# A change to a kernel

A Trainium2 kernel in Tile. Each change is traced through the code before it is run; then its result is given, and at the end why.

## The inputs

From the reference program:

~~~python
kernel_name = 'mk_gps_d2_gnn_r8_e1eda8'
~~~

The reference program's inputs, by name, type and shape:

~~~text
x: float32 [1250, 512]
src: int32 [20000]
dst: int32 [20000]
L0_gnn_W_self: float32 [512, 512]
L0_gnn_W_neigh: float32 [512, 512]
L0_gnn_bias: float32 [512]
L0_gnn_gamma: float32 [512]
L0_gnn_beta: float32 [512]
L0_mix_w: float32 [256, 512]
L0_mix_Wkqv: float32 [512, 1536]
L0_mix_bkqv: float32 [1536]
L0_mix_Wo: float32 [512, 512]
L0_mix_bo: float32 [512]
L0_mix_W1: float32 [512, 512]
L0_mix_b1: float32 [512]
L0_mix_W2: float32 [512, 512]
L0_mix_b2: float32 [512]
L0_mix_g1: float32 [512]
L0_mix_be1: float32 [512]
L0_mix_g2: float32 [512]
L0_mix_be2: float32 [512]
L0_ffn_r_w1: float32 [512, 128]
L0_ffn_r_b1: float32 [128]
L0_ffn_r_w2: float32 [128, 3]
L0_ffn_r_b2: float32 [3]
L0_ffn_wq0: float32 [512, 512]
L0_ffn_wk0: float32 [512, 512]
L0_ffn_wv0: float32 [512, 512]
L0_ffn_wo0: float32 [512, 512]
L0_ffn_wq1: float32 [512, 512]
L0_ffn_wk1: float32 [512, 256]
L0_ffn_wv1: float32 [512, 256]
L0_ffn_wo1: float32 [512, 512]
L0_ffn_wq2: float32 [512, 512]
L0_ffn_wk2: float32 [512, 64]
L0_ffn_wv2: float32 [512, 64]
L0_ffn_wo2: float32 [512, 512]
L1_gnn_eps: float32 []
L1_gnn_W1: float32 [512, 1024]
L1_gnn_b1: float32 [1024]
L1_gnn_g1: float32 [1024]
L1_gnn_be1: float32 [1024]
L1_gnn_W2: float32 [1024, 512]
L1_gnn_b2: float32 [512]
L1_gnn_g2: float32 [512]
L1_gnn_be2: float32 [512]
L1_mix_W_in: float32 [512, 512]
L1_mix_b_in: float32 [512]
L1_mix_Wq: float32 [64, 32]
L1_mix_Wk: float32 [64, 32]
L1_mix_Wv: float32 [64, 64]
L1_mix_W_out: float32 [512, 512]
L1_mix_b_out: float32 [512]
L1_ffn_W_router: float32 [512, 32]
L1_ffn_b_router: float32 [32]
L1_ffn_W_up: float32 [8, 512, 1365]
L1_ffn_b_up: float32 [8, 1365]
L1_ffn_W_down: float32 [32, 1365, 512]
L1_ffn_b_down: float32 [32, 512]
~~~

## The kernel

This version passes the check below. Parts that the changes do not touch are left out, as marked.

~~~python
from contextlib import ExitStack
import concourse.bass as bass
import concourse.tile as tile
from concourse import mybir
from concourse.masks import make_identity
from concourse._compat import with_exitstack
F32 = mybir.dt.float32
BF16 = mybir.dt.bfloat16
I16 = mybir.dt.int16
I32 = mybir.dt.int32
U32 = mybir.dt.uint32
AF = mybir.ActivationFunctionType
ALU = mybir.AluOpType
AX = mybir.AxisListType
PSUM = bass.MemoryType.PSUM
DRAM = bass.MemoryType.DRAM
N = 1250
E = 20000
D = 512
P = 128
TP = 125
NT = N // TP
EC = E // TP
ND = D // P
HEADS = 8
DH = 64
FM = 256
NE = 32
NG = 8
CAP = N // NE
FF = 1365
NF = 11
FT = FF - (NF - 1) * P
SL = 32
CH = EC // NT
SLACK = 3
HN = N // 2
PACK = 4096
CHUNKS = [range(max(0, CH * t - SLACK), min(EC, CH * (t + 1) + SLACK)) for t in range(NT)]
TILES = [[t for t in range(NT) if c in CHUNKS[t]] for c in range(EC)]
assert max(len(c) for c in CHUNKS) * TP < PACK
BLOCKS = [(0, 4), (4, 4), (8, 2)]
VEC = {}
# ... lines 44 to 49 left out
NVEC = sum(w for _, w in VEC.values())
ROWS = {n: i for i, n in enumerate(("gnn_bias", "gnn_gamma", "gnn_beta", "mix_bv", "mix_bo", "mix_b2"))}
@with_exitstack
def kernel_body(ctx: ExitStack, tc: tile.TileContext, t, out):
    nc = tc.nc
    cons = ctx.enter_context(tc.tile_pool(name="cons", bufs=1))
    small = ctx.enter_context(tc.tile_pool(name="small", bufs=4))
    resp = ctx.enter_context(tc.tile_pool(name="resp", bufs=1))
    dramp = ctx.enter_context(tc.tile_pool(name="dramp", bufs=1, space=DRAM))
    w8 = tc.alloc_tile_pool(name="w8", bufs=4)
    xr = resp.tile([TP, NT, D], F32, name="xr")
    for i in range(NT):
        nc.gpsimd.dma_start(xr[:, i, :], t["x"][i * TP:(i + 1) * TP, :])
    early = tc.alloc_tile_pool(name="early", bufs=1)
    ident = cons.tile([P, P], F32, name="ident")
    make_identity(nc, ident)
    ones = cons.tile([P, P], F32, name="ones")
    nc.vector.memset(ones, 1.0)
    neghalf = early.tile([P, FM], F32, name="neghalf")
    nc.vector.memset(neghalf, -0.5)
    eps5 = cons.tile([P, 1], F32, name="eps5")
    nc.vector.memset(eps5, 1e-5)
    iota = early.tile([P, N + 3], I16, name="iota")
    nc.gpsimd.iota(iota, pattern=[[1, N + 3]], base=0, channel_multiplier=0, allow_small_or_imprecise_dtypes=True)
    vec = cons.tile([P, NVEC], F32, name="vec")
    nc.sync.dma_start(vec, t["vec"])
    misc = cons.tile([P, 36], F32, name="misc")
    nc.sync.dma_start(misc, t["misc"].to_broadcast([P, 36]))
    edges = early.tile([TP, 2, EC], F32, name="edges")
    smod = early.tile([TP, EC], F32, name="smod")
    sval = early.tile([TP, EC], F32, name="sval")
    near = early.tile([1, 1], I32, name="near")
    wr = cons.tile([P, ND, NE], F32, name="wr")
    nc.sync.dma_start(wr, t["W_router"].rearrange("(k p) n -> p k n", p=P))
    def v_(name, c, p=P):
        a = VEC[name][0] + c
        return vec[:p, a:a + 1]
    def load_w(ap, name):
        w = w8.tile([P, ND, D], F32, name=name, tag="w8")
        nc.sync.dma_start(w, ap.rearrange("(k p) n -> p k n", p=P))
        return w
    def row(pool, name, tag="row"):
        r = pool.tile([TP, D], F32, name=name, tag=tag)
        nc.sync.dma_start(r, t["rows"][ROWS[name]:ROWS[name] + 1, :].to_broadcast([TP, D]))
        return r
    def stats(src, tiles):
        mv = small.tile([TP, NT, 2], F32, name="mv")
        rs = small.tile([TP, NT], F32, name="rs")
        a, b = tiles[0], tiles[-1] + 1
        for i in tiles:
            st = small.tile([TP, 6], F32, name="st")
            nc.vector.bn_stats(st, src(i))
            nc.vector.bn_aggr(mv[:, i, :], st)
        nc.scalar.activation(rs[:, a:b], mv[:, a:b, 1], AF.Sqrt, bias=eps5[:TP])
        nc.vector.reciprocal(rs[:, a:b], rs[:, a:b])
        return mv, rs
    def norm(dst, src, mv, rs, i):
        nc.vector.tensor_scalar(dst, src, mv[:, i, 0:1], rs[:, i:i + 1], ALU.subtract, ALU.mult)
    def to_T(psum, src, tiles, put):
        for c in range(ND):
            ps = psum.tile([P, 512], F32, name="ps_t", tag="mm")
            for j, i in enumerate(tiles):
                nc.tensor.transpose(ps[:, j * TP:(j + 1) * TP], src(i)[:, c * P:(c + 1) * P], ident[:TP, :TP])
            put(c, ps[:, :len(tiles) * TP])
    def mm_T(psum, w, xT, nk, m, width, put):
        ps = psum.tile([P, 512], F32, name="ps_f", tag="mm")
        for k in range(nk):
            nc.tensor.matmul(ps[:, :width], w(k)[:, m * P:(m + 1) * P], xT(k), start=k == 0, stop=k == nk - 1)
        put(ps[:, :width])
    def mm_N(psum, terms, put, width=D):
        ps = psum.tile([TP, 512], F32, name="ps_n", tag="mm")
        for k, (a, b) in enumerate(terms):
            nc.tensor.matmul(ps[:, :width], a, b, start=k == 0, stop=k == len(terms) - 1)
        put(ps[:, :width])
    def tiles_of(b):
        return list(range(b[0], b[0] + b[1]))
    def span(b):
        return slice(b[0] * TP, (b[0] + b[1]) * TP)
    with ExitStack() as l0:
        bigp = l0.enter_context(tc.tile_pool(name="l0big", bufs=1))
        xn = bigp.tile([TP, NT, D], F32, name="xn")
        mv, rs = stats(lambda i: xr[:, i, :], range(NT))
        for i in range(NT):
            norm(xn[:, i, :], xr[:, i, :], mv, rs, i)
        with tc.tile_pool(name="ed", bufs=1) as ed, tc.tile_pool(name="edps", bufs=1, space=PSUM) as edps:
            eidx = ed.tile([EC // 2, 2, 2, TP], I32, name="eidx")
            for j, n in enumerate(("src", "dst")):
                nc.gpsimd.dma_start(eidx[:, j, :, :], t[n].rearrange("(h c e) -> c h e", h=2, e=TP))
            eflt = ed.tile([EC // 2, 4, TP], F32, name="eflt")
            nc.vector.tensor_copy(eflt, eidx.rearrange("c j h e -> c (j h) e"))
            ps = edps.tile([P, 4, EC // 2], F32, name="ps_e")
# ... lines 141 to 146 left out
            step = ed.tile([TP, 11, CH], F32, name="step")
            nc.gpsimd.iota(step, pattern=[[TP, 11], [0, CH]], base=0, channel_multiplier=0, allow_small_or_imprecise_dtypes=True)
            step = step.rearrange("p a b -> p (a b)")
            over = ed.tile([TP, EC], F32, name="over")
# ... lines 151 to 153 left out
            under = ed.tile([TP, EC], F32, name="under")
# ... lines 155 to 158 left out
            bad = small.tile([TP, 1], F32, name="bad")
            nc.vector.tensor_reduce(bad, over, AX.X, ALU.add)
            ps = edps.tile([P, 512], F32, name="ps_b")
            nc.tensor.matmul(ps[:1, 0:1], bad, ones[:TP, 0:1], start=True, stop=True)
            nc.vector.tensor_scalar(near, ps[:1, 0:1], 0.0, None, ALU.is_equal)
        with ExitStack() as mx:
            big = mx.enter_context(tc.tile_pool(name="mxbig", bufs=1))
            blk = mx.enter_context(tc.tile_pool(name="mxblk", bufs=2))
            psum = mx.enter_context(tc.tile_pool(name="mxps", bufs=8, space=PSUM))
            wk = load_w(t["mix_Wkqv"][:, 0:D], "wk")
            wT = big.tile([P, ND, FM], F32, name="wT")
# ... lines 170 to 176 left out
            x2T = big.tile([P, ND, N], F32, name="x2T")
            mv2, rs2 = stats(lambda i: xn[:, i, :], range(NT))
            for b in BLOCKS:
                x2 = blk.tile([TP, 4, D], F32, name="x2")
                for i in tiles_of(b):
                    norm(x2[:, i - b[0], :], xn[:, i, :], mv2, rs2, i)
                def put(c, ps):
                    nc.vector.tensor_scalar(x2T[:, c, span(b)], ps, v_("mix_g1", c), v_("mix_be1", c), ALU.mult, ALU.add)
                to_T(psum, lambda i: x2[:, i - b[0], :], tiles_of(b), put)
            kp = big.tile([TP, NT, FM], F32, name="kp")
            qpT = big.tile([P, 2, N], F32, name="qpT")
            vn = big.tile([TP, NT, D], F32, name="vn")
            def project(w, bias, b):
                a = blk.tile([P, ND, 500], F32, name="kq")
                a2 = blk.tile([P, ND, 500], F32, name="kq2")
                width = b[1] * TP
                for m in range(ND):
                    def put(ps):
                        nc.vector.tensor_scalar(a[:, m, :width], ps, v_(bias, m), None, ALU.add)
                        nc.scalar.activation(a2[:, m, :width], ps, AF.Square, bias=v_(bias, m))
                    mm_T(psum, lambda k: w[:, k, :], lambda k: x2T[:, k, span(b)], ND, m, width, put)
                return a, a2
# ... lines 199 to 215 left out
            for b in BLOCKS:
                qT, q2T = project(wq, "mix_bq", b)
                width = b[1] * TP
                for m in range(2):
                    ps = psum.tile([P, 512], F32, name="ps_q", tag="mm")
# ... lines 221 to 226 left out
            ksum = big.tile([P, 2, P], F32, name="ksum")
            kv = big.tile([P, 2, D], F32, name="kv")
            for m in range(2):
                ps = psum.tile([P, 512], F32, name="ps_ks", tag="mm")
# ... lines 231 to 233 left out
                ps = psum.tile([P, 512], F32, name="ps_kv", tag="mm")
# ... lines 235 to 239 left out
            for b in BLOCKS:
                width = b[1] * TP
                ps = psum.tile([P, 512], F32, name="ps_d", tag="mm")
                for m in range(2):
                    nc.tensor.matmul(ps[:, :width], ksum[:, m, :], qpT[:, m, span(b)], start=m == 0, stop=m == 1)
                rd = blk.tile([P, 500], F32, name="rd")
                nc.vector.tensor_scalar(rd[:, :width], ps[:, :width], 1e-8, None, ALU.add)
                nc.vector.reciprocal(rd[:, :width], rd[:, :width])
                yT = blk.tile([P, ND, 500], F32, name="yT", tag="kq")
# ... lines 249 to 260 left out
            for b in BLOCKS:
                width = b[1] * TP
                h = blk.tile([TP, 4, D], F32, name="h", tag="x2")
                hT = blk.tile([P, ND, 500], F32, name="hT", tag="kq2")
                for i in tiles_of(b):
                    norm(h[:, i - b[0], :], vn[:, i, :], mv3, rs3, i)
                def put(c, ps):
                    nc.vector.tensor_scalar(hT[:, c, :width], ps, v_("mix_g2", c), v_("mix_be2", c), ALU.mult, ALU.add)
                to_T(psum, lambda i: h[:, i - b[0], :], tiles_of(b), put)
                gT = blk.tile([P, ND, 500], F32, name="gT", tag="kq")
# ... lines 271 to 275 left out
                for i in tiles_of(b):
                    s = slice((i - b[0]) * TP, (i - b[0] + 1) * TP)
                    nc.gpsimd.tensor_tensor(vn[:, i, :], vn[:, i, :], b2, ALU.add)
                    def put(ps):
                        nc.vector.tensor_add(vn[:, i, :], ps, vn[:, i, :])
                        nc.gpsimd.tensor_tensor(xr[:, i, :], xr[:, i, :], vn[:, i, :], ALU.add)
                    mm_N(psum, [(gT[:, k, s], w2[:, k, :]) for k in range(ND)], put)
        atp = tc.alloc_tile_pool(name="atp", bufs=1, side="right")
        AT = atp.tile([TP, NT, N], F32, name="AT")
# ... lines 285 to 287 left out
        with tc.If(flag == 1) as cmp:
            with tc.tile_pool(name="ohs", bufs=32) as oh, tc.tile_pool(name="dec", bufs=2) as dec, \
                    tc.tile_pool(name="ohps", bufs=2, space=PSUM) as ohps, tc.tile_pool(name="otps", bufs=4, space=PSUM) as otps:
                rows_of = {}
                def one_hot(c):
                    os = oh.tile([TP, HN], BF16, name="os")
                    nc.vector.tensor_scalar(os, iota[:TP, :HN], smod[:, c:c + 1], sval[:, c:c + 1], ALU.is_equal, ALU.mult)
                    a, n = TILES[c][0] * TP, len(TILES[c])
                    od = oh.tile([TP, 2 * TP + 3], BF16, name="od")
                    nc.vector.tensor_scalar(
                        od[:, :n * TP + 3], iota[:TP, a:a + n * TP + 3], edges[:, 1, c:c + 1], None, ALU.is_equal
                    )
                    return os, od
                for d in range(NT):
                    ps = ohps.tile([P, 2, 512], F32, name="ps_a")
# ... lines 303 to 311 left out
                    A = dec.tile([TP, N], F32, name="A")
                    for n, (x, y) in enumerate(((0, 313), (313, HN))):
                        v, lo, hi = ps[:TP, n, :y - x], A[:, x:y], A[:, HN + x:HN + y]
                        nc.vector.tensor_scalar(hi, v, -0.34 * PACK, 1.0 / PACK, ALU.add, ALU.mult)
                        nc.vector.tensor_scalar(hi, hi, 12582912.0, 12582912.0, ALU.add, ALU.subtract)
                        nc.vector.scalar_tensor_tensor(lo, hi, -float(PACK), v, op0=ALU.mult, op1=ALU.add)
                    for b in BLOCKS:
                        pt = otps.tile([TP, 4, TP], F32, name="ps_at")
                        for i in tiles_of(b):
                            nc.tensor.transpose(pt[:, i - b[0], :], A[:, i * TP:(i + 1) * TP], ident[:TP, :TP])
                        nc.scalar.copy(AT[:, b[0]:b[0] + b[1], d * TP:(d + 1) * TP], pt[:, :b[1], :])
        with cmp.Else():
            with tc.tile_pool(name="oh", bufs=6) as oh, tc.tile_pool(name="ohpg", bufs=2, space=PSUM) as ohps:
                for q in range(NT // 2):
                    pss = [ohps.tile([TP, 3, 512], F32, name=f"ps_a{j}", bufs=1) for j in range(2)]
                    for c in range(EC):
                        os = oh.tile([TP, 2 * TP], BF16, name="osg")
                        od = oh.tile([TP, N], BF16, name="odg")
                        nc.vector.tensor_scalar(
                            os, iota[:TP, q * 2 * TP:(q + 1) * 2 * TP], edges[:, 0, c:c + 1], None, ALU.is_equal
                        )
                        nc.vector.tensor_scalar(od, iota[:TP, :N], edges[:, 1, c:c + 1], None, ALU.is_equal)
                        for j in range(2):
                            for n, b in enumerate(BLOCKS):
                                nc.tensor.matmul(
                                    pss[j][:, n, :b[1] * TP], os[:, j * TP:(j + 1) * TP], od[:, span(b)],
                                    start=c == 0, stop=c == EC - 1,
                                )
                    for j in range(2):
                        for n, b in enumerate(BLOCKS):
                            nc.scalar.copy(AT[:, 2 * q + j, span(b)], pss[j][:, n, :b[1] * TP])
        with ExitStack() as gn:
            big = gn.enter_context(tc.tile_pool(name="gnbig", bufs=1))
            blk = gn.enter_context(tc.tile_pool(name="gnblk", bufs=2))
            psum = gn.enter_context(tc.tile_pool(name="gnps", bufs=8, space=PSUM))
# ... lines 347 to 349 left out
            xnT = big.tile([P, ND, N], F32, name="xnT")
            for b in BLOCKS:
                to_T(psum, lambda i: xn[:, i, :], tiles_of(b), lambda c, ps: nc.any.tensor_copy(xnT[:, c, span(b)], ps))
            for b in BLOCKS:
                width = b[1] * TP
                ps = psum.tile([P, 512], F32, name="ps_g", tag="mm")
                for i in range(NT):
                    nc.tensor.matmul(ps[:, :width], ones[:TP, :], AT[:, i, span(b)], start=i == 0, stop=i == NT - 1)
                rdeg = blk.tile([P, 500], F32, name="rdeg")
                nc.vector.tensor_scalar(rdeg[:, :width], ps[:, :width], 1.0, None, ALU.max)
                nc.vector.reciprocal(rdeg[:, :width], rdeg[:, :width])
                nmT = blk.tile([P, ND, 500], F32, name="nmT")
                for m in range(ND):
                    mm_T(
                        psum, lambda k: xn[:, k, :], lambda k: AT[:, k, span(b)], NT, m, width,
                        lambda ps: nc.vector.tensor_mul(nmT[:, m, :width], ps, rdeg[:, :width]),
                    )
                h = blk.tile([TP, 4, D], F32, name="hg")
                for i in tiles_of(b):
                    s = slice((i - b[0]) * TP, (i - b[0] + 1) * TP)
                    mm_N(
                        psum,
# ... lines 372 to 382 left out
    early.release()
    with ExitStack() as at:
        qkv = at.enter_context(tc.tile_pool(name="qkv", bufs=1))
        qT = qkv.tile([P, ND, N], F32, name="qT")
        kT = qkv.tile([P, ND, N], F32, name="kT")
        vn = qkv.tile([TP, NT, D], F32, name="va")
        with ExitStack() as rt:
            big = rt.enter_context(tc.tile_pool(name="rtbig", bufs=1))
            tmp = rt.enter_context(tc.tile_pool(name="rttmp", bufs=2))
            psum = rt.enter_context(tc.tile_pool(name="rtps", bufs=8, space=PSUM))
            rw1 = big.tile([P, ND, P], F32, name="rw1")
            nc.sync.dma_start(rw1, t["r_w1"].rearrange("(k p) n -> p k n", p=P))
            rw2 = big.tile([P, 3], F32, name="rw2")
            nc.sync.dma_start(rw2, t["r_w2"])
            rowid = big.tile([P, ND], F32, name="rowid")
            nc.gpsimd.iota(rowid, pattern=[[P, ND]], base=0, channel_multiplier=1, allow_small_or_imprecise_dtypes=True)
            xaT = big.tile([P, ND, N], F32, name="xaT")
            mv, rs = stats(lambda i: xr[:, i, :], range(NT))
            for b in BLOCKS:
                xa = {i: tmp.tile([TP, D], F32, name="xa", bufs=6) for i in tiles_of(b)}
                for i in tiles_of(b):
                    norm(xa[i], xr[:, i, :], mv, rs, i)
                to_T(
                    psum, lambda i: xa[i], tiles_of(b),
                    lambda c, ps: nc.any.tensor_copy(xaT[:, c, span(b)], ps),
                )
            mean = big.tile([P, ND], F32, name="mean")
            nc.vector.tensor_reduce(mean, xaT, AX.X, ALU.add)
            nc.vector.tensor_scalar(mean, mean, 1.0 / N, None, ALU.mult)
            ps = psum.tile([P, 512], F32, name="ps_r", tag="mm")
            for k in range(ND):
                nc.tensor.matmul(ps[:, 0:1], rw1[:, k, :], mean[:, k:k + 1], start=k == 0, stop=k == ND - 1)
            hid = big.tile([P, 1], F32, name="hid")
            nc.scalar.activation(hid, ps[:, 0:1], AF.Relu, bias=v_("r_b1", 0))
            hidb = big.tile([P, P], F32, name="hidb")
            nc.vector.tensor_scalar(hidb, ones, hid, None, ALU.mult)
            ps = psum.tile([P, 512], F32, name="ps_l", tag="mm")
            nc.tensor.matmul(ps[:, 0:3], hidb, rw2, start=True, stop=True)
            lg = big.tile([P, 3], F32, name="lg")
            nc.vector.tensor_add(lg, ps[:, 0:3], misc[:, 0:3])
            top = big.tile([P, 1], F32, name="top")
            nc.vector.tensor_reduce(top, lg, AX.X, ALU.max)
            is_ = big.tile([P, 2], F32, name="is_")
            nc.vector.tensor_scalar(is_, lg[:, 0:2], top, None, ALU.is_equal)
            sel = big.tile([P, 2], F32, name="sel")
            nc.vector.tensor_scalar(sel[:, 0:1], is_[:, 0:1], -1.0, 1.0, ALU.mult, ALU.add)
            nc.vector.tensor_scalar(sel[:, 1:2], is_[:, 1:2], -1.0, 2.0, ALU.mult, ALU.add)
            pick = big.tile([P, 1], F32, name="pick")
            nc.vector.tensor_scalar(pick, sel[:, 0:1], sel[:, 1:2], float(D), ALU.mult, ALU.mult)
            rows = big.tile([P, ND], I32, name="rows")
            nc.vector.tensor_scalar(rows, rowid, pick, None, ALU.add)
            wa = {}
            for n in ("wq", "wk", "wv", "wo"):
                wa[n] = w8.tile([P, ND, D], F32, name="a_" + n, tag="w8")
                for k in range(ND):
                    nc.gpsimd.indirect_dma_start(
                        out=wa[n][:, k, :], out_offset=None, in_=t[n],
                        in_offset=bass.IndirectOffsetOnAxis(ap=rows[:, k:k + 1], axis=0),
                    )
            for n, dst in (("wk", kT), ("wq", qT)):
                for b in BLOCKS:
                    for m in range(ND):
                        mm_T(
                            psum, lambda k: wa[n][:, k, :], lambda k: xaT[:, k, span(b)], ND, m, b[1] * TP,
                            lambda ps: nc.any.tensor_copy(dst[:, m, span(b)], ps),
                        )
            for i in range(NT):
                mm_N(
                    psum, [(xaT[:, k, i * TP:(i + 1) * TP], wa["wv"][:, k, :]) for k in range(ND)],
                    lambda ps: nc.any.tensor_copy(vn[:, i, :], ps),
                )
        with ExitStack() as sm:
            pp = sm.enter_context(tc.tile_pool(name="pp", bufs=3))
            ptp = sm.enter_context(tc.tile_pool(name="ptp", bufs=2))
            psc = sm.enter_context(tc.tile_pool(name="psc", bufs=2, space=PSUM))
            ppt = sm.enter_context(tc.tile_pool(name="ppt", bufs=2, space=PSUM))
            SCALE = DH ** -0.5
            for h in range(HEADS):
                c, p0 = h // 2, (h % 2) * DH
                hp = slice(p0, p0 + DH)
                for g in range(NT // 2):
                    probs = []
                    for i in (2 * g, 2 * g + 1):
                        sc = psc.tile([TP, 3, 512], F32, name="sc")
                        for n, b in enumerate(BLOCKS):
                            nc.tensor.matmul(
                                sc[:, n, :b[1] * TP], qT[hp, c, i * TP:(i + 1) * TP], kT[hp, c, span(b)],
                                start=True, stop=True,
                            )
                        nm = small.tile([TP, 2], F32, name="nm")
                        nc.vector.tensor_reduce(nm[:, 0:1], sc[:, 0:2, :500], AX.XY, ALU.max, negate=True)
                        nc.vector.tensor_reduce(nm[:, 1:2], sc[:, 2, :250], AX.X, ALU.max, negate=True)
                        nb = small.tile([TP, 1], F32, name="nb")
                        nc.vector.tensor_scalar(nb, nm[:, 0:1], nm[:, 1:2], SCALE, ALU.min, ALU.mult)
                        pr = pp.tile([TP, N], F32, name="pr")
                        sums = small.tile([TP, 2], F32, name="sums")
                        nc.scalar.activation(
                            pr[:, 0:1000].rearrange("p (a b) -> p a b", a=2), sc[:, 0:2, :500], AF.Exp,
                            bias=nb, scale=SCALE, accum_out=sums[:, 0:1],
                        )
                        nc.scalar.activation(pr[:, 1000:N], sc[:, 2, :250], AF.Exp, bias=nb, scale=SCALE, accum_out=sums[:, 1:2])
                        ri = small.tile([TP, 1], F32, name="ri")
                        nc.vector.tensor_add(ri, sums[:, 0:1], sums[:, 1:2])
                        nc.vector.reciprocal(ri, ri)
                        nc.vector.tensor_scalar(pr, pr, ri, None, ALU.mult)
                        probs.append(pr)
                    pT = ptp.tile([TP, NT, 2 * TP], F32, name="pT")
                    for k in range(0, NT, 2):
                        ps = ppt.tile([P, 2, 2 * TP], F32, name="ps_p", tag="pt")
                        for kk in range(2):
                            for j in range(2):
                                nc.tensor.transpose(
                                    ps[:TP, kk, j * TP:(j + 1) * TP], probs[j][:, (k + kk) * TP:(k + kk + 1) * TP], ident[:TP, :TP]
                                )
                        nc.any.tensor_copy(pT[:, k:k + 2, :], ps[:TP])
                    ps = ppt.tile([P, 2, 2 * TP], F32, name="ps_o", tag="pt")
                    for k in range(NT):
                        nc.tensor.matmul(
                            ps[hp, 0, :], vn[:, k, h * DH:(h + 1) * DH], pT[:, k, :], start=k == 0, stop=k == NT - 1
                        )
                    nc.any.tensor_copy(qT[hp, c, g * 2 * TP:(g + 1) * 2 * TP], ps[hp, 0, :])
        with tc.tile_pool(name="aops", bufs=4, space=PSUM) as psum:
            for i in range(NT):
                mm_N(
                    psum, [(qT[:, k, i * TP:(i + 1) * TP], wa["wo"][:, k, :]) for k in range(ND)],
                    lambda ps: nc.vector.tensor_add(xr[:, i, :], ps, xr[:, i, :]),
                )
    LOADS = [w for g in range(NG) for w in [("up", g)] + [("down", 4 * g + j) for j in range(4)]]
    FIRST, SECOND = 2, 4
    pools, expw = [], {}
    def load(n):
        while len(expw) < min(n, len(LOADS)):
            k = len(expw)
            pool = pools[0 if k % (FIRST + SECOND) < FIRST else 1]
            kind, j = LOADS[k]
            w = pool.tile([P, NF * D], F32, name="expw", tag="expw")
            if kind == "up":
                w = w[:, :ND * FF].rearrange("p (k f) -> p k f", k=ND)
                nc.sync.dma_start(w, t["W_up"][j].rearrange("(k p) f -> p k f", p=P))
            else:
                w = w.rearrange("p (k h) -> p k h", k=NF)
                nc.sync.dma_start(w, t["W_down"][j].rearrange("(k p) h -> p k h", p=P))
            expw[kind, j] = w
    with ExitStack() as l1:
        bigp = l1.enter_context(tc.tile_pool(name="l1big", bufs=1))
        psum = l1.enter_context(tc.tile_pool(name="l1ps", bufs=8, space=PSUM))
        xT = bigp.tile([P, ND, N], F32, name="xT")
        hT = bigp.tile([P, ND, N], F32, name="hT1")
        with tc.tile_pool(name="xn3p", bufs=1) as xp:
            xn = xp.tile([TP, NT, D], F32, name="xn3")
            mv, rs = stats(lambda i: xr[:, i, :], range(NT))
            w1 = [load_w(t["l1_W1"][:, j * D:(j + 1) * D], f"l1w1{j}") for j in range(2)]
            w2 = [load_w(t["l1_W2"][j * D:(j + 1) * D, :], f"l1w2{j}") for j in range(2)]
            for b in BLOCKS:
                for i in tiles_of(b):
                    norm(xn[:, i, :], xr[:, i, :], mv, rs, i)
                to_T(psum, lambda i: xn[:, i, :], tiles_of(b), lambda c, ps: nc.any.tensor_copy(xT[:, c, span(b)], ps))
            eps1 = small.tile([P, 1], F32, name="eps1")
            nc.vector.tensor_scalar(eps1, misc[:, 35:36], 1.0, None, ALU.add)
            for b in BLOCKS:
                for m in range(ND):
                    mm_T(
                        psum, lambda k: xn[:, k, :], lambda k: AT[:, k, span(b)], NT, m, b[1] * TP,
                        lambda ps: nc.vector.scalar_tensor_tensor(
                            hT[:, m, span(b)], xT[:, m, span(b)], eps1, ps, op0=ALU.mult, op1=ALU.add
                        ),
                    )
        atp.release()
        pools.append(ctx.enter_context(tc.tile_pool(name="expa", bufs=FIRST, side="right", reuse_waits="tile")))
        load(FIRST)
        def batch_norm_relu(dst, z, g, be):
            st = small.tile([P, 3, 6], F32, name="bst")
            for n, b in enumerate(BLOCKS):
                nc.vector.bn_stats(st[:, n, :], z[:, span(b)])
            mv = small.tile([P, 2], F32, name="bmv")
            nc.vector.bn_aggr(mv, st)
            sc = small.tile([P, 2], F32, name="bsc")
            nc.scalar.activation(sc[:, 0:1], mv[:, 1:2], AF.Sqrt, bias=eps5)
            nc.vector.reciprocal(sc[:, 0:1], sc[:, 0:1])
            nc.vector.tensor_mul(sc[:, 0:1], sc[:, 0:1], g)
            nc.vector.tensor_scalar(dst, z, mv[:, 0:1], sc[:, 0:1], ALU.subtract, ALU.mult)
            nc.scalar.activation(dst, dst, AF.Relu, bias=be)
        zp = l1.enter_context(tc.tile_pool(name="zp", bufs=1))
        zT = zp.tile([P, 2 * ND, N], F32, name="zT")
        for m in range(2 * ND):
            for b in BLOCKS:
                mm_T(
                    psum, lambda k: w1[m // ND][:, k, :], lambda k: hT[:, k, span(b)], ND, m % ND, b[1] * TP,
                    lambda ps: nc.scalar.activation(zT[:, m, span(b)], ps, AF.Identity, bias=v_("b1", m)),
                )
            batch_norm_relu(zT[:, m, :], zT[:, m, :], v_("g1", m), v_("be1", m))
        gT = hT
        for m in range(ND):
            for b in BLOCKS:
                mm_T(
                    psum, lambda k: w2[k // ND][:, k % ND, :], lambda k: zT[:, k, span(b)], 2 * ND, m, b[1] * TP,
                    lambda ps: nc.scalar.activation(gT[:, m, span(b)], ps, AF.Identity, bias=v_("b2", m)),
                )
            batch_norm_relu(gT[:, m, :], gT[:, m, :], v_("g2", m), v_("be2", m))
            nc.gpsimd.tensor_tensor(gT[:, m, :], gT[:, m, :], xT[:, m, :], ALU.add)
        with ExitStack() as sa:
            big = sa.enter_context(tc.tile_pool(name="sabig", bufs=1))
            blk = sa.enter_context(tc.tile_pool(name="sablk", bufs=2))
            win = load_w(t["l1_W_in"], "win")
            wout = load_w(t["l1_W_out"], "wout")
            bq = big.tile([P, 2 * SL], F32, name="bq")
            bk = big.tile([P, 2 * SL], F32, name="bk")
            bvv = big.tile([P, P], F32, name="bvv")
            for w, n, width in ((bq, "l1_Wq", SL), (bk, "l1_Wk", SL), (bvv, "l1_Wv", DH)):
                nc.vector.memset(w, 0.0)
                for j in range(2):
                    nc.sync.dma_start(w[j * DH:(j + 1) * DH, j * width:(j + 1) * width], t[n])
            xmT = zT[:, 0:ND, :]
            kn = zT[:TP, ND:2 * ND, :].rearrange("p a b -> p (a b)")[:, :NT * 2 * P].rearrange("p (a b) -> p a b", a=NT)
            qsT, kes = xT[:, 0:2, :], xT[:, 2:4, :]
            for b in BLOCKS:
                for m in range(ND):
                    mm_T(
# ... lines 601 to 603 left out
            rsum = big.tile([P, 2], F32, name="rsum")
            for j in range(2):
                ke = kes[:, j, :]
                for b in BLOCKS:
                    ps = psum.tile([P, 512], F32, name="ps_k", tag="mm")
# ... lines 609 to 613 left out
                nm = small.tile([P, 1], F32, name="knm")
                nc.vector.tensor_reduce(nm, ke, AX.X, ALU.max, negate=True)
                nc.scalar.activation(ke, ke, AF.Exp, bias=nm, accum_out=rsum[:, j:j + 1])
                for b in BLOCKS:
                    ps = psum.tile([TP, 512], F32, name="ps_kt", tag="mm")
# ... lines 619 to 624 left out
            vn = big.tile([TP, NT, D], F32, name="vs")
            for i in range(NT):
                s = slice(i * TP, (i + 1) * TP)
                pq = psum.tile([TP, 8, SL], F32, name="ps_q1", tag="mm")
                pv = psum.tile([TP, 512], F32, name="ps_v1", tag="mm")
# ... lines 630 to 634 left out
                mq = small.tile([TP, 8, 1], F32, name="mq")
                nc.vector.tensor_reduce(mq[:, :, 0], pq, AX.X, ALU.max)
                qe = blk.tile([TP, 8, SL], F32, name="qe")
# ... lines 638 to 642 left out
                ps = psum.tile([P, 2, TP], F32, name="ps_qt", tag="mm")
# ... lines 644 to 646 left out
            kvb = big.tile([P, 2, 256], F32, name="kvb")
            nc.vector.memset(kvb, 0.0)
            for j in range(2):
                ps = psum.tile([P, 512], F32, name="ps_kv1", tag="mm")
# ... lines 651 to 657 left out
            for b in BLOCKS:
                width = b[1] * TP
                qkvT = w8.tile([P, ND, D], F32, name="qkvT", tag="w8")
                for m in range(ND):
                    j, r = m // 2, slice((m % 2) * DH, (m % 2 + 1) * DH)
                    ps = psum.tile([P, 512], F32, name="ps_qk", tag="mm")
# ... lines 664 to 674 left out
                for i in tiles_of(b):
                    ps = psum.tile([TP, 512], F32, name="ps_x", tag="mm")
# ... lines 677 to 681 left out
    pools.append(ctx.enter_context(tc.tile_pool(name="expb", bufs=SECOND, reuse_waits="tile")))
    psum = ctx.enter_context(tc.tile_pool(name="mops", bufs=8, space=PSUM))
    load(FIRST + SECOND)
    moe = ctx.enter_context(tc.tile_pool(name="moe", bufs=1))
    sidx = moe.tile([40, NE], I32, name="sidx")
    pgat = moe.tile([P, NE // 2], F32, name="pgat")
    gidx = moe.tile([P, NE // 2], I32, name="gidx")
    xd = dramp.tile([N, D], F32, name="xd")
    with ExitStack() as ro:
        big = ro.enter_context(tc.tile_pool(name="robig", bufs=1))
        blk = ro.enter_context(tc.tile_pool(name="roblk", bufs=2))
        xf = xr
        pT = big.tile([NE, N], F32, name="probT")
        mv, rs = stats(lambda i: xr[:, i, :], range(NT))
        for b in BLOCKS:
            xfT = blk.tile([P, ND, 500], F32, name="xfT")
# ... lines 698 to 704 left out
            ps2 = psum.tile([NE, 512], F32, name="ps_pt", tag="mm")
            for i in tiles_of(b):
                s = slice((i - b[0]) * TP, (i - b[0] + 1) * TP)
                pr = small.tile([TP, NE], F32, name="rpr")
# ... lines 709 to 712 left out
                nm = small.tile([TP, 1], F32, name="rnm")
                nc.vector.tensor_reduce(nm, pr, AX.X, ALU.max, negate=True)
                su = small.tile([TP, 1], F32, name="rsu")
# ... lines 716 to 720 left out
        top = big.tile([NE, 40], F32, name="topv")
        tix = big.tile([NE, 40], U32, name="topi")
# ... lines 723 to 727 left out
        lay = big.tile([NE, 2, P], F32, name="lay")
# ... lines 729 to 732 left out
        ps = psum.tile([P, 2, NE // 2, 2], F32, name="ps_lay", tag="mm")
# ... lines 734 to 740 left out
    tokp = ctx.enter_context(tc.tile_pool(name="tokp", bufs=2))
    onep = ctx.enter_context(tc.tile_pool(name="onep", bufs=4))
    def tokens(g):
        tT = tokp.tile([P, ND, 4, CAP], F32, name="tT")
        for a in range(2):
            tok = tokp.tile([P, D], F32, name="tok")
# ... lines 747 to 750 left out
            ps = psum.tile([P, ND, 2, 64], F32, name="ps_tok", tag="mm")
# ... lines 752 to 756 left out
    for g in range(NG):
        tT = tokens(g)
        wu = expw["up", g]
        act = tokp.tile([P, NF, 4 * CAP], F32, name="act")
        nc.gpsimd.memset(act[64:, NF - 1, :], 1.0)
        for f in range(NF):
            fw = P if f < NF - 1 else FT
            ps = psum.tile([P, 512], F32, name="ps_up", tag="mm")
# ... lines 765 to 771 left out
        for a in range(2):
            pair = 2 * g + a
            wgt = onep.tile([P, D], F32, name="wgt")
            ps = psum.tile([P, 512], F32, name="ps_dn", tag="mm")
# ... lines 776 to 782 left out
            for j in range(2):
# ... lines 784 to 788 left out
                )
def _layout(np, a):
    f = np.float32
    def cols(v):
        v = np.asarray(v, f).reshape(-1)
        return v.reshape(-1, P).T
# ... lines 795 to 809 left out
    down[:, FF] = a["L1_ffn_b_down"]
    def heads(n):
        ws = [np.asarray(a[f"L0_ffn_{n}{i}"]) for i in range(3)]
        ws = [np.repeat(w.reshape(D, -1, DH), D // w.shape[1], axis=1).reshape(D, D) for w in ws]
        return np.concatenate(ws)
# ... lines 815 to 830 left out
def kernel(**inputs):
# ... lines 832 to 836 left out
    for name, a in _layout(np, inputs).items():
        a = np.ascontiguousarray(a)
        arrays[f"in_{name}"] = a
        aps[name] = nc.dram_tensor(f"in_{name}", a.shape, mybir.dt.from_np(a.dtype), kind="ExternalInput").ap()
    out = nc.dram_tensor("out_x", (N, D), F32, kind="ExternalOutput").ap()
# ... lines 842 to 846 left out
~~~

## The check

Each version is built for the chip and then run in the instruction-level simulator with its race detector on. The run must end, and the outputs must be finite and agree with the reference within bounds. A version can fail by a data race, a semaphore race, a deadlock, NaN or inf, wrong values, a read of memory that it has not written, or a refusal by the build. The simulator fills memory that was never written with NaN and refuses most reads of bytes that still belong to an earlier tile. Tile gives a tile its slot at its first write; tiles of one tag take their slots in the order in which the code first writes them, while other ready work may be reordered; a deadlock over slots is found when the kernel is built. The race detector takes semaphore waits and drains, with what follows from them, as order. Queue order serves between TensorE's matmuls and transposes, except in the row-tile case below; on another engine it does not order a compute instruction's write after an earlier compute instruction's read, whatever the distance. It also counts as data races, when nothing orders them, two engines on one PSUM bank and 32-partition quadrant, reads included; two matmuls from different row tiles of one tiling mode into one bank and quadrant; and two Pool instructions in which different Q7 cores both read or both write the same 16 partitions, the cores being counted from each operand's start partition. A wait on an engine's compute instruction covers its earlier compute instructions. Most reads of SBUF or PSUM bytes last written under another tensor's name are refused, padding included.

## Change 1, to the kernel above

~~~diff
--- before.py
+++ after.py
@@ -57,6 +57,7 @@
     resp = ctx.enter_context(tc.tile_pool(name="resp", bufs=1))
     dramp = ctx.enter_context(tc.tile_pool(name="dramp", bufs=1, space=DRAM))
     w8 = tc.alloc_tile_pool(name="w8", bufs=4)
+    atd = dramp.tile([N, N], F32, name="atd")
     xr = resp.tile([TP, NT, D], F32, name="xr")
     for i in range(NT):
         nc.gpsimd.dma_start(xr[:, i, :], t["x"][i * TP:(i + 1) * TP, :])
@@ -380,6 +381,9 @@
                     nc.vector.tensor_mul(hi, hi, gg)
                     nc.gpsimd.tensor_tensor(hi, hi, ge, ALU.add)
                     nc.gpsimd.tensor_tensor(xr[:, i, :], xr[:, i, :], hi, ALU.add)
+        for i in range(NT):
+            nc.sync.dma_start(atd[i * TP:(i + 1) * TP, :], AT[:, i, :])
+        atp.release()
     early.release()
     with ExitStack() as at:
         qkv = at.enter_context(tc.tile_pool(name="qkv", bufs=1))
@@ -439,68 +443,121 @@
                         out=wa[n][:, k, :], out_offset=None, in_=t[n],
                         in_offset=bass.IndirectOffsetOnAxis(ap=rows[:, k:k + 1], axis=0),
                     )
+            SCALE = DH ** -0.5
             for n, dst in (("wk", kT), ("wq", qT)):
                 for b in BLOCKS:
                     for m in range(ND):
-                        mm_T(
-                            psum, lambda k: wa[n][:, k, :], lambda k: xaT[:, k, span(b)], ND, m, b[1] * TP,
-                            lambda ps: nc.any.tensor_copy(dst[:, m, span(b)], ps),
-                        )
+                        def put(ps):
+                            if n == "wq":
+                                nc.scalar.activation(dst[:, m, span(b)], ps, AF.Copy, scale=SCALE)
+                            else:
+                                nc.any.tensor_copy(dst[:, m, span(b)], ps)
+                        mm_T(psum, lambda k: wa[n][:, k, :], lambda k: xaT[:, k, span(b)], ND, m, b[1] * TP, put)
             for i in range(NT):
                 mm_N(
                     psum, [(xaT[:, k, i * TP:(i + 1) * TP], wa["wv"][:, k, :]) for k in range(ND)],
                     lambda ps: nc.any.tensor_copy(vn[:, i, :], ps),
                 )
         with ExitStack() as sm:
-            pp = sm.enter_context(tc.tile_pool(name="pp", bufs=3))
-            ptp = sm.enter_context(tc.tile_pool(name="ptp", bufs=2))
-            psc = sm.enter_context(tc.tile_pool(name="psc", bufs=2, space=PSUM))
+            pp = sm.enter_context(tc.tile_pool(name="pp", bufs=8))
+            ptp = sm.enter_context(tc.tile_pool(name="ptp", bufs=4))
+            nrm = sm.enter_context(tc.tile_pool(name="nrm", bufs=2))
+            psc = sm.enter_context(tc.tile_pool(name="psc", bufs=1, space=PSUM))
             ppt = sm.enter_context(tc.tile_pool(name="ppt", bufs=2, space=PSUM))
-            SCALE = DH ** -0.5
-            for h in range(HEADS):
-                c, p0 = h // 2, (h % 2) * DH
-                hp = slice(p0, p0 + DH)
-                for g in range(NT // 2):
-                    probs = []
-                    for i in (2 * g, 2 * g + 1):
-                        sc = psc.tile([TP, 3, 512], F32, name="sc")
-                        for n, b in enumerate(BLOCKS):
+            ppo = sm.enter_context(tc.tile_pool(name="ppo", bufs=1, space=PSUM))
+            KB = 250
+            PIECES = ((0, 0, 2), (1, 0, 1), (1, 1, 2), (0, 2, 2), (1, 3, 2), (0, 4, 1))
+            G = NT // 2
+            steps = [(g, c) for g in range(G) for c in range(HEADS // 2)]
+            live = {}
+            class Step:
+                def __init__(self, g, c):
+                    self.g, self.c = g, c
+                    self.sums = small.tile([TP, 2, 2], F32, name="sums")
+                    self.pr = {}
+                    self.pT = [None, None]
+            def half(n, j):
+                new, mid, old = (live.get(n - i) for i in range(3))
+                if new:
+                    i = 2 * new.g + j
+                    sc = psc.tile([TP, 10, 256], F32, name="sc")
+                    for e, p, m in PIECES:
+                        r = slice(e * DH, (e + 1) * DH)
+                        nc.tensor.matmul(
+                            sc[:, 5 * e + p:5 * e + p + m, :KB], qT[r, new.c, i * TP:(i + 1) * TP],
+                            kT[r, new.c, p * KB:(p + m) * KB].rearrange("p (a b) -> p a b", b=KB), start=True, stop=True,
+                        )
+                if mid:
+                    pT = mid.pT[j] = ptp.tile([TP, NT, 2 * TP], F32, name="pT")
+                def turn(k):
+                    if not mid:
+                        return None
+                    ps = ppt.tile([P, 2, 2 * TP], F32, name="ps_p", tag="pt")
+                    for kk in range(2):
+                        for q in range(2):
+                            nc.tensor.transpose(
+                                ps[:TP, kk, q * TP:(q + 1) * TP],
+                                mid.pr[q, j][:, (2 * k + kk) * TP:(2 * k + kk + 1) * TP], ident[:TP, :TP],
+                            )
+                    return ps
+                def put(copy, k, ps):
+                    if mid:
+                        copy(pT[:, 2 * k:2 * k + 2, :], ps[:TP])
+                def value(ks):
+                    if not old:
+                        return
+                    if ks[0] == 0 and not j:
+                        old.o = ppo.tile([P, 2 * TP], F32, name="ps_o")
+                    for k in (5 * j + x for x in ks):
+                        for e in range(2):
+                            h = 2 * old.c + e
                             nc.tensor.matmul(
-                                sc[:, n, :b[1] * TP], qT[hp, c, i * TP:(i + 1) * TP], kT[hp, c, span(b)],
-                                start=True, stop=True,
+                                old.o[e * DH:(e + 1) * DH, :], vn[:, k, h * DH:(h + 1) * DH], old.pT[e][:, k, :],
+                                start=k == 0, stop=k == NT - 1,
                             )
-                        nm = small.tile([TP, 2], F32, name="nm")
-                        nc.vector.tensor_reduce(nm[:, 0:1], sc[:, 0:2, :500], AX.XY, ALU.max, negate=True)
-                        nc.vector.tensor_reduce(nm[:, 1:2], sc[:, 2, :250], AX.X, ALU.max, negate=True)
-                        nb = small.tile([TP, 1], F32, name="nb")
-                        nc.vector.tensor_scalar(nb, nm[:, 0:1], nm[:, 1:2], SCALE, ALU.min, ALU.mult)
-                        pr = pp.tile([TP, N], F32, name="pr")
-                        sums = small.tile([TP, 2], F32, name="sums")
-                        nc.scalar.activation(
-                            pr[:, 0:1000].rearrange("p (a b) -> p a b", a=2), sc[:, 0:2, :500], AF.Exp,
-                            bias=nb, scale=SCALE, accum_out=sums[:, 0:1],
-                        )
-                        nc.scalar.activation(pr[:, 1000:N], sc[:, 2, :250], AF.Exp, bias=nb, scale=SCALE, accum_out=sums[:, 1:2])
-                        ri = small.tile([TP, 1], F32, name="ri")
-                        nc.vector.tensor_add(ri, sums[:, 0:1], sums[:, 1:2])
-                        nc.vector.reciprocal(ri, ri)
-                        nc.vector.tensor_scalar(pr, pr, ri, None, ALU.mult)
-                        probs.append(pr)
-                    pT = ptp.tile([TP, NT, 2 * TP], F32, name="pT")
-                    for k in range(0, NT, 2):
-                        ps = ppt.tile([P, 2, 2 * TP], F32, name="ps_p", tag="pt")
-                        for kk in range(2):
-                            for j in range(2):
-                                nc.tensor.transpose(
-                                    ps[:TP, kk, j * TP:(j + 1) * TP], probs[j][:, (k + kk) * TP:(k + kk + 1) * TP], ident[:TP, :TP]
-                                )
-                        nc.any.tensor_copy(pT[:, k:k + 2, :], ps[:TP])
-                    ps = ppt.tile([P, 2, 2 * TP], F32, name="ps_o", tag="pt")
-                    for k in range(NT):
-                        nc.tensor.matmul(
-                            ps[hp, 0, :], vn[:, k, h * DH:(h + 1) * DH], pT[:, k, :], start=k == 0, stop=k == NT - 1
-                        )
-                    nc.any.tensor_copy(qT[hp, c, g * 2 * TP:(g + 1) * 2 * TP], ps[hp, 0, :])
+                def softmax(e):
+                    pr = new.pr[j, e] = pp.tile([TP, N], F32, name="pr")
+                    nc.scalar.activation(
+                        pr.rearrange("p (a b) -> p a b", b=KB), sc[:, 5 * e:5 * e + 5, :KB], AF.Exp, bias=nm[:, e:e + 1],
+                        accum_out=new.sums[:, j, e:e + 1],
+                    )
+                p0 = turn(0)
+                put(nc.scalar.copy, 0, p0)
+                p1 = turn(1)
+                put(nc.scalar.copy, 1, p1)
+                if new:
+                    nm = small.tile([TP, 2], F32, name="nm")
+                    for e in range(2):
+                        nc.vector.tensor_reduce(nm[:, e:e + 1], sc[:, 5 * e:5 * e + 5, :KB], AX.XY, ALU.max, negate=True)
+                        softmax(e)
+                value((0, 1))
+                put(nc.vector.tensor_copy, 2, turn(2))
+                value((2, 3))
+                put(nc.vector.tensor_copy, 3, turn(3))
+                value((4,))
+                put(nc.scalar.copy, 4, turn(4))
+                if old and j == 0:
+                    rs = nrm.tile([TP, 2, 2], F32, name="rsm")
+                    nc.vector.reciprocal(rs, old.sums)
+                    ps = ppt.tile([P, 2, 2 * TP], F32, name="ps_rs", tag="pt")
+                    for q in range(2):
+                        for e in range(2):
+                            rb = nrm.tile([TP, DH], F32, name="rb", bufs=4)
+                            nc.vector.tensor_scalar(rb, ones[:TP, :DH], rs[:, q, e:e + 1], None, ALU.mult)
+                            nc.tensor.matmul(
+                                ps[e * DH:(e + 1) * DH, 0, q * TP:(q + 1) * TP], rb, ident[:TP, :TP], start=True, stop=True
+                            )
+                    old.rT = nrm.tile([P, 2 * TP], F32, name="rT")
+                    nc.scalar.copy(old.rT, ps[:, 0, :])
+                if old and j == 1:
+                    nc.vector.tensor_mul(qT[:, old.c, old.g * 2 * TP:(old.g + 1) * 2 * TP], old.o, old.rT)
+            with tc.manual_schedule(engines={mybir.EngineType.PE, mybir.EngineType.Activation, mybir.EngineType.DVE}):
+                for n in range(len(steps) + 2):
+                    if n < len(steps):
+                        live[n] = Step(*steps[n])
+                    for j in range(2):
+                        half(n, j)
+                    live.pop(n - 2, None)
         with tc.tile_pool(name="aops", bufs=4, space=PSUM) as psum:
             for i in range(NT):
                 mm_N(
@@ -528,6 +585,10 @@
         psum = l1.enter_context(tc.tile_pool(name="l1ps", bufs=8, space=PSUM))
         xT = bigp.tile([P, ND, N], F32, name="xT")
         hT = bigp.tile([P, ND, N], F32, name="hT1")
+        atp = tc.alloc_tile_pool(name="atp2", bufs=1, side="right")
+        AT = atp.tile([TP, NT, N], F32, name="AT1")
+        for i in range(NT):
+            nc.sync.dma_start(AT[:, i, :], atd[i * TP:(i + 1) * TP, :])
         with tc.tile_pool(name="xn3p", bufs=1) as xp:
             xn = xp.tile([TP, NT, D], F32, name="xn3")
             mv, rs = stats(lambda i: xr[:, i, :], range(NT))
~~~

### Trace

1. The hunks, in order.
- Hunk 1 adds the DRAM tile `atd` [1250, 1250] in `dramp`.
- Hunk 2 copies `AT[:, i, :]` to `atd` on the sync queue and releases `atp`.
- Hunk 3a applies `SCALE` when the `wq` result leaves PSUM into `qT`.
- Hunk 3b sets the pools `pp` 8, `ptp` 4, `nrm` 2, `psc` 1, `ppt` 2, `ppo` 1. It pipelines attention over 20 steps `(g, c)`, with `sc` [125, 10, 256], six score matmuls from `PIECES`, normalisation moved after the value matmuls, all under `tc.manual_schedule`.
- Hunk 4 allocates `atp2`, with `AT1` reloaded from `atd`.

2. The spill. Ten DMAs write rows 0..124 up to 1125..1249 of `atd`, and ten read the same ranges under the same name, so every byte is written before it is read. `AT` is fully written in both the `If` and `Else` branches. `atp` is rebound in the same function, so the later `atp.release()` frees `atp2`, and `AT` in the layer-1 lambdas is `AT1`. `atp2` takes the 50,000 bytes per partition that `atp` held at that point before.

3. The scale. `AF.Copy` with an immediate `scale=SCALE` reads PSUM and writes SBUF on ScalarE, both legal. `put` runs inside `mm_T` before `n`, `m` or `b` change. The scores come out scaled by 0.125, so `exp(sc + nm)` with `nm` the negated maximum is the same numerator as before.

4. PSUM space. `sc` is 10 × 256 × 4 = 10,240 bytes, 5 banks. Tag `pt` is 2 × 250 × 4 = 2,000 bytes, one bank, two slots. `ps_o` is 1,000 bytes, padded to one bank. The total is 5 + 2 + 1 = 8 banks, 16,384 bytes, which fills PSUM exactly.

5. SBUF space in the softmax scope, per partition. `pp` 8 × 5,000 = 40,000, `ptp` 4 × 10,000 = 40,000, `nrm` about 3,100. Before: 15,000 + 20,000 plus `AT` 50,000 = 85,000. Now about 83,100, with `AT` gone. The scope shrinks.

6. Banks of the score matmuls. One index of `sc` is 1,024 bytes, so bank b holds indices 2b and 2b+1. The output starts at index `5 * e + p`:
- (0,0,2): indices 0-1, bank 0, operands at partitions 0..63.
- (1,0,1): index 5, bank 2, partitions 64..127.
- (1,1,2): indices 6-7, bank 3, partitions 64..127.
- (0,2,2): indices 2-3, bank 1, partitions 0..63.
- (1,3,2): indices 8-9, bank 4, partitions 64..127.
- (0,4,1): index 4, bank 2, partitions 0..63.

Each output lies inside one bank with at most 500 columns. All ten indices are written in columns 0..249, and the readers take `:KB` only, so the padding is never read. Each matmul has `start=True, stop=True`, so a cleared written-bit loses no sum.

7. Bank 2 on TensorE: do two row tiles write it? Index 4 covers bytes 4,096..5,119 and index 5 bytes 5,120..6,143, both in bank 2. Piece (1,0,1) reads `qT[r, ...]` and `kT[r, ...]` with `r = slice(64, 128)`; piece (0,4,1) has `r = slice(0, 64)`. The Trainium skill, "TensorE: Matmul & The Clock Gate", states that the row position of the tile follows the partition where the operands start. These are therefore row tiles 64 and 0, both with K = 64 and M = 125, the same tiling mode. Both write output partitions 0..124, all four quadrants. The Trainium skill, "PSUM — Partial Sum Buffer", states that different row tiles may not use one bank at the same time, that software must synchronise them, and that disjoint columns of a bank still collide.

8. What orders the pair? They write disjoint bytes of one tile, so no data dependency links them. Tile serialises same-bank pairs of two different engines, and gives two TensorE instructions queue order only. The check accepts queue order on TensorE except across row tiles. Three matmuls lie between the second and the sixth piece, but distance is not a wait or a drain. At n = 0, j = 0 only `new` is live, so the six matmuls stand back to back, and none between them waits on the second one's completion. `manual_schedule` fixes issue order; no printed line adds a wait. The old code took a fresh `sc` tile per head and query tile, each written from one row tile, with slot reuse waiting on the readers. That protection is gone. The pair is unordered in the first half-step and in all 40.

9. Bank 2 between VectorE and ScalarE. `tensor_reduce` for e = 1 reads indices 5..9 while the `Exp` for e = 0 reads 0..4; both touch bank 2. Both lie in one tensor on two engines, which Tile's bank tracking serialises, so the reduce follows the activation. It costs time and closes.

10. Value and reciprocal matmuls. `old.o[e*64:(e+1)*64]` uses operands starting at partition 0, one row tile, with outputs in quadrants 0-1 and 2-3. The two groups clear bits in separate quadrants. k runs 0..4 at j = 0 and 5..9 at j = 1, start at 0, stop at 9. `ps_rs` gets four single matmuls covering partitions 0..127 and columns 0..249 of `ps[:, 0, :]`; `rb.T @ ident` places `rs[q-token, e]` in the column of that token, as the final `tensor_mul` needs. That multiply has one PSUM input.

11. Slots under the fixed order.
- `pr`: step n writes four. The fifth to eighth belong to n = 1. At n = 2, j = 0 the new two reuse slots of step 0's `pr` tiles, all last read at n = 1. Free.
- `pT`: two per step. At n = 3, j = 0 the fifth reuses step 0's first, read through n = 2, j = 1. Free.
- `sums`: three live of four.
- `pt`: `p0` and `p1` are copied by ScalarE before the `Exp`, so `turn(2)` finds a slot.
- `ps_o`: released by the multiply at j = 1, earlier on VectorE than anything the next use blocks.
- `sc`: one slot, freed by the previous half's reduces and activations, which need only earlier TensorE work.

No cycle appears.

12. `qT` in place. Step (g, c) reads `qT[:, c, 250g..250g+249]` at n and overwrites it at n + 2; no other step reads that region before the `wo` matmuls. The last step, (4, 3), finishes at n = 21.

13. Weighing. Space fits, values trace correctly, and no slot cycle shows. The fault certain on every schedule is that of steps 7 and 8: pieces (1,0,1) and (0,4,1) write bank 2 of `sc` from different row tiles with only queue order between them. The full PSUM and `manual_schedule` leave a lesser possibility of a build refusal or deadlock, which no printed line shows. The forecast is a data race at the first score half-step.

Verdict before the run: it fails with a data race (chance of passing: 17 in 100).

### Result

The version failed with a data race.

~~~text
PsumBankConflict: PSUM bank conflict (core 0): PE WRITE(sc_11506) and the earlier PE WRITE(sc_11506) both use PSUM bank 2, partitions 0-31, and nothing orders them: the earlier instruction is PE instruction #1956 and engine PE is only synchronized with PE instructions through #1954. PSUM collision: two Tensor Engine matmuls from different row tiles (stationary operands at SBUF partitions 64 and 0, tiling mode 64x128) write the same PSUM bank quadrant (partitions 0-124 and 0-124) without ordering. The PE array runs different row tiles of one tiling mode concurrently; on trn2 this is NRT error 1004 (PSUM_COLLISION) at 4 or more fp32 columns per matmul and silently wrong sums at 1-2 columns.
Prior Instruction I-11508 :  PE Matmult out=[dt.float32@sc_11506_set+1280:[[2560, 125], [1, 250]]] in=[dt.float32@kT_11063_set+320000:[[5000, 64], [1, 250]], dt.float32@qT_11062_set+320000:[[5000, 64], [1, 125]]] start_tensor_calc=True stop_tensor_calc=True tile_size=(64, 128) tile_position=(64, 0) 
Current Instruction I-11512 :  PE Matmult out=[dt.float32@sc_11506_set+1024:[[2560, 125], [1, 250]]] in=[dt.float32@kT_11063_set+1000:[[5000, 64], [1, 250]], dt.float32@qT_11062_set:[[5000, 64], [1, 125]]] start_tensor_calc=True stop_tensor_calc=True tile_size=(64, 128) tile_position=(0, 0)  update:S[PE_49]+=6
~~~

## Trying a fix

Steps 7 and 8 found this. I-11508 at `sc+1280` is piece (1,0,1), row tile 64; I-11512 at `sc+1024` is (0,4,1), row tile 0; both use bank 2. PE is synchronized only through #1954, short of #1956. A real wait must separate them, because PSUM is full.

~~~diff
--- before.py
+++ after.py
@@ -482,10 +482,12 @@
                     i = 2 * new.g + j
                     sc = psc.tile([TP, 10, 256], F32, name="sc")
-                    for e, p, m in PIECES:
-                        r = slice(e * DH, (e + 1) * DH)
-                        nc.tensor.matmul(
-                            sc[:, 5 * e + p:5 * e + p + m, :KB], qT[r, new.c, i * TP:(i + 1) * TP],
-                            kT[r, new.c, p * KB:(p + m) * KB].rearrange("p (a b) -> p a b", b=KB), start=True, stop=True,
-                        )
+                    def score(pieces):
+                        for e, p, m in pieces:
+                            r = slice(e * DH, (e + 1) * DH)
+                            nc.tensor.matmul(
+                                sc[:, 5 * e + p:5 * e + p + m, :KB], qT[r, new.c, i * TP:(i + 1) * TP],
+                                kT[r, new.c, p * KB:(p + m) * KB].rearrange("p (a b) -> p a b", b=KB), start=True, stop=True,
+                            )
+                    score(PIECES[:5])
                 if mid:
                     pT = mid.pT[j] = ptp.tile([TP, NT, 2 * TP], F32, name="pT")
@@ -528,6 +530,8 @@
                 if new:
                     nm = small.tile([TP, 2], F32, name="nm")
-                    for e in range(2):
+                    for e in (1, 0):
                         nc.vector.tensor_reduce(nm[:, e:e + 1], sc[:, 5 * e:5 * e + 5, :KB], AX.XY, ALU.max, negate=True)
+                        if e == 1:
+                            score(PIECES[5:])
                         softmax(e)
                 value((0, 1))
~~~

The reduce for e = 1 waits for piece (1,0,1) and reads bank 2. Piece (0,4,1) then writes that bank, so Tile makes TensorE wait for the reduce, which orders the pair. Every new wait points backwards in the printed order, so no slot cycle appears, and PSUM stays at 8 banks. The risks are that the bank tracking misses a write after a read of disjoint bytes, or a later fault that this one hid. Chance of passing: 83 in 100.

The patched version passed the check.

The run confirms that the wait is seen by the check and that this fault hid no second one that the check finds; the patched version was not run on a chip. It cures the fault, and gives up the early issue of piece `(0, 4, 1)`, which now stands behind `turn(1)` and a reduce. "A real wait must separate them, because PSUM is full" is too strong: one slot for tag `pt` would leave six banks for `sc`.

## Why change 1 failed

The rule is in the Trainium skill, "PSUM — Partial Sum Buffer": different row tiles may not write one bank and quadrant at once, and software must order them. Before the change each `sc` tile was written from one row tile, and its reuse waited on the readers. On a chip the collision is a fault (status 1004 at 4 or more columns; here 250); whether these two matmuls overlap, with three between them, was not run.

The trace in hindsight. Steps 6 to 8 decided it, and they hold. The results settle the doubts of step 13: the build accepted eight banks and `manual_schedule`, with no slot deadlock. Step 8 took it that `manual_schedule` adds no wait, which no printed line shows; the message confirms it for this pair. "First score half-step" is borne out too: the `qT` offsets in the message, 320000 (64 rows of 5000) and 0, put both matmuls at c = 0, i = 0. The failing version does not test steps 3, 9, 10 and 12 to the end. The patched version ran through them and passed, with VectorE and ScalarE still sharing bank 2 as in step 9, though the readers for e = 1 now come first.

To carry over. When a change packs outputs of matmuls whose operands start at different partitions into one PSUM tile, map every output to its bank. For any bank and quadrant written from two row tiles of one tiling mode, find a semaphore wait or a drain that orders the writes; queue order and distance do not count.
